# A change to a kernel

A Trainium2 kernel in raw Bass. Each change is traced through the code before it is run; then its result is given, and at the end why.

## The inputs

The reference program's inputs, by name, type and shape:

~~~text
x: float32 [4, 512, 128]
ctx_1024: float32 [4, 32, 128]
mask_BxSxS2_bf1: bool [4, 512, 32]
mask_BxS2_bf1: bool [4, 32]
mask_BxS2_ff1: float32 [4, 32]
L0_xattn_qkv_w: float32 [384, 128]
L0_xattn_qkv_b: float32 [384]
L0_xattn_sa_out_w: float32 [128, 128]
L0_xattn_sa_out_b: float32 [128]
L0_xattn_in_proj_w: float32 [384, 128]
L0_xattn_in_proj_b: float32 [384]
L0_xattn_mha_out_w: float32 [128, 128]
L0_xattn_mha_out_b: float32 [128]
L0_xattn_lin1_w: float32 [512, 128]
L0_xattn_lin1_b: float32 [512]
L0_xattn_lin2_w: float32 [128, 512]
L0_xattn_lin2_b: float32 [128]
L0_xattn_ln1_g: float32 [128]
L0_xattn_ln1_b: float32 [128]
L0_xattn_ln2_g: float32 [128]
L0_xattn_ln2_b: float32 [128]
L0_xattn_ln3_g: float32 [128]
L0_xattn_ln3_b: float32 [128]
L0_ffn_w_switch: float32 [128, 8]
L0_ffn_b_switch: float32 [8]
L0_ffn_w1: float32 [8, 128, 512]
L0_ffn_b1: float32 [8, 512]
L0_ffn_w2: float32 [8, 512, 128]
L0_ffn_b2: float32 [8, 128]
L1_xattn_Wq: float32 [128, 128]
L1_xattn_Wkv: float32 [128, 256]
L1_xattn_Wo: float32 [128, 128]
L1_ffn_slot_query: float32 [1, 16, 128]
L1_ffn_d_Wq: float32 [128, 128]
L1_ffn_d_Wk: float32 [128, 128]
L1_ffn_d_Wv: float32 [128, 128]
L1_ffn_d_Wo: float32 [128, 128]
L1_ffn_d_bq: float32 [128]
L1_ffn_d_bk: float32 [128]
L1_ffn_d_bv: float32 [128]
L1_ffn_d_bo: float32 [128]
L1_ffn_c_Wq: float32 [128, 128]
L1_ffn_c_Wk: float32 [128, 128]
L1_ffn_c_Wv: float32 [128, 128]
L1_ffn_c_Wo: float32 [128, 128]
L1_ffn_c_bq: float32 [128]
L1_ffn_c_bk: float32 [128]
L1_ffn_c_bv: float32 [128]
L1_ffn_c_bo: float32 [128]
L1_ffn_e_ln_g: float32 [16, 128]
L1_ffn_e_ln_b: float32 [16, 128]
L1_ffn_e_W1: float32 [16, 128, 512]
L1_ffn_e_b1: float32 [16, 512]
L1_ffn_e_Wg: float32 [16, 128, 512]
L1_ffn_e_bg: float32 [16, 512]
L1_ffn_e_W2: float32 [16, 512, 128]
L1_ffn_e_b2: float32 [16, 128]
L2_xattn_Wq: float32 [64, 128]
L2_xattn_Wk: float32 [64, 128]
L2_xattn_Wv: float32 [64, 128]
L2_xattn_Wout: float32 [128, 64]
L2_ffn_w_g: float32 [128, 8]
L2_ffn_c_fc: float32 [8, 128, 512]
L2_ffn_c_proj: float32 [8, 512, 128]
L3_xattn_wq: float32 [128, 128]
L3_xattn_bq: float32 [128]
L3_xattn_wk: float32 [128, 128]
L3_xattn_bk: float32 [128]
L3_xattn_wv: float32 [128, 128]
L3_xattn_bv: float32 [128]
L3_xattn_wo: float32 [128, 128]
L3_xattn_bo: float32 [128]
L3_ffn_router_w: float32 [8, 128]
L3_ffn_w1: float32 [8, 128, 256]
L3_ffn_b1: float32 [8, 256]
L3_ffn_w2: float32 [8, 256, 128]
L3_ffn_b2: float32 [8, 128]
~~~

## The kernel

This version passes the check below. Parts that the changes do not touch are left out, as marked.

~~~python
from contextlib import ExitStack
import numpy as np
import concourse.bass as bass
from concourse import mybir
ALU = mybir.AluOpType
ACT = mybir.ActivationFunctionType
AX = mybir.AxisListType
F32 = mybir.dt.float32
BF16 = mybir.dt.bfloat16
F32R = mybir.dt.float32r
U8 = mybir.dt.uint8
U32 = mybir.dt.uint32
P = 128
B = 4
S = 512
D = 128
NK = 32
C = S // P
E = 8
# ... lines 20 to 22 left out
CAP0 = int(0.5 * B * S / E)
CAP2 = int(2 * 1.25 * B * S / E)
# ... lines 25 to 55 left out
SEQ0 = [("stats", None, "x"), ("scale", "xn"), ("fuse",), ("turn", "xn", D, None, None), ("keys",), ("out", "L0so"),
# ... lines 57 to 60 left out
        ("stats", "out", "r"), ("scale", "x3"), ("gain",), ("stats", "x3", "x"), ("scale", "xn"),
        ("turn", "xn", D, None, None), ("router", "wr0"),
        ("count", "m0"), ("invert",)]
SEQ1 = [("stats", "m0", "x", "only"), ("turn", "x", D, None, None), *folded("L1"),
        ("stats", "out2", "x"), ("scale", "xn"), ("turn", "xn", D, None, "CB"), ("project", "Dk"), ("values",),
        ("dscore", 0), ("dscore", 1), ("dnorm",), ("dturn",), ("daverage",)]
SEQ2 = [*attention("CB"), ("out", "CBo"),
        ("stats", "out", "x", "only"), ("turn", "x", D, None, None), *folded("L2"),
        ("stats", "out2", "x", "also"), ("turn", "x", D, None, None), ("router", "wr2"), ("count", "m2"), ("place", "m2"), ("turn", "xs", D, None, None)]
CHOICE = SEQ2.index(("router", "wr2"))
SEQ3 = [("sum",), ("stats", "m2", "x"), ("scale", "xn"), ("turn", "xn", D, None, "L3"), ("project", "L3q"), *attention("L3"),
        ("out", "L3o"), ("stats", "out", "x"), ("scale", "xn"), ("turn", "xn", D, None, None), ("router", "wr3"), ("gap",), ("first",)]
AHEAD = 2 * B
LEAD = 6
BUSY_TURN = (4, 5, 5, 4)
NORM_X3 = 4
# ... lines 77 to 83 stand in the diff
ROW_SCALE = sum(q[0] == "scale" for q in SEQ0) - 1
LAST_TURN = sum(q[0] == "turn" for q in SEQ0 + SEQ1 + SEQ2 + SEQ3) - 1
TURNS_TO_SLOTS = sum(q[0] == "turn" for q in SEQ0 + SEQ1)
ALL_TURNS = [q[1] for q in SEQ0 + SEQ1 + SEQ2 + SEQ3 if q[0] == "turn"]
MIX_TURN = {q[3:]: i for i, q in enumerate(ALL_TURNS) if q.startswith("mix")}
def tiles_of(k):
    return BY_TOKEN[ALL_TURNS[k][3:]] if ALL_TURNS[k].startswith("mix") else tuple(range(B))
def told(k):
    return sum(q not in ("x", "xs") for q in ALL_TURNS[:k])
def turns(k, t):
    return sum(len(tiles_of(i)) for i in range(k)) + sum(i <= t for i in tiles_of(k))
def wavefront(make, seq, late=None, rising=None):
    stages = [make[name](*how) if name in make else None for name, *how in seq]
    for step in range(len(stages) + B - 1):
        order = list(reversed(range(B)))
        if late and 0 <= step - B + 1 < len(seq) and seq[step - B + 1][0] == late:
# ... lines 100 to 149 left out
def constants():
# ... lines 151 to 158 left out
    out[:, slice(*CON_AT["tokid"])] = 2 * S * (np.arange(B * C) // C) + 2 * C * p[:, None] + np.arange(B * C) % C
# ... lines 160 to 178 left out
def build(nc, ins, out):
    ctx = ExitStack()
    with ctx:
# ... lines 182 to 192 left out
        xnR = under("xnR", [P, B, S])
        xn = sb("xn", [P, B * C, D])
        xTR = under("xTR", [P, B, S])
        xT = sb("xT", [P, B, S])
        qTR = under("qTR", [P, B, S])
        qT = sb("qT", [P, B, S])
        bigR = under("bigR", [P, 4, B, S])
        rank_hot = under("rank_hot", [P, B * C, P], BF16)
        big = sb("big", [P, 4, B, S])
# ... lines 202 to 231 left out
        kr = under("kr", [P, NL0])
        kr_w = sb("kr_w", [P, NL0])
# ... lines 234 to 246 left out
        rz = sb("rz", [P, S])
        ring_flat = ring[:, :, :].rearrange("p a b -> p (a b)")
        w3 = moe_w[:, 0:E // 2, :].rearrange("p a (c n) -> p (a c) n", c=2)
        w1_high = {"m2": ring_r[:, :, :].rearrange("p a b -> p (a b)")[:, 0:E * 512].rearrange("p (e n) -> p e n", e=E),
                   "m3": moe_r[:, E // 2:E // 2 + E // 4, :].rearrange("p a (c n) -> p (a c) n", c=4)}
        w1_low = {"m2": moe_r[:, :, 0:512],
# ... lines 253 to 265 left out
        kf_t = xT[:, 0, 0:2 * B * NK]
# ... lines 267 to 285 left out
        have = sb("have", [P, 2 * B * C])
# ... lines 287 to 323 left out
        row_d = nc.dram_tensor("row0", (B * S, D), F32, kind="Internal").ap()
        tok_d = {"m2": nc.dram_tensor("tok2", (E * CAP2, D + 1), F32, kind="Internal").ap()}
        res_d = {"m0": nc.dram_tensor("res0", (B * S, D), F32, kind="Internal").ap(),
                 "m2": nc.dram_tensor("res2", (2 * B * S, D), F32, kind="Internal").ap()}
# ... lines 328 to 336 left out
        ld_m2 = sem("ld_m2")
# ... lines 338 to 345 left out
        gy_mm, gy_sb = sem("gy_mm"), sem("gy_sb")
# ... lines 347 to 374 left out
        kb_ready, kr_ready, b3_in, split = sem("kb_ready"), sem("kr_ready"), sem("b3_in"), sem("split")
        x_high, x_low, low_ready = sem("x_high"), sem("x_low"), sem("low_ready")
        o_var, o_rstd = sem("o_var"), sem("o_rstd")
        slot_mm, slot_rows, slot_zero, e_h, e_silu, ey_use = (
            sem(n) for n in ("slot_mm", "slot_rows", "slot_zero", "e_h", "e_silu", "ey_use"))
        def W(name):
            return sq[:, slice(*SQ_AT[name])]
        def V(name, i=0, n=None):
            lo, hi = COL_AT[name]
            return col[:, lo + i:lo + i + (n or 1)]
        def ROW(name):
            return row[:, slice(*ROW_AT[name])]
        def K(name):
            return con[:, slice(*CON_AT[name])]
        ident = K("ident")
        def bc(ap, shape, axes):
# ... lines 391 to 398 stand in the diff
                "L2": vr[0:64, :, :].rearrange("p b (c k) -> p b c k", c=C)}
        keys_in = V("ctxT", 0, B * NK)
        block = ctx.enter_context(nc.Block())
        def by_expert(ap):
            return ap.rearrange("p (k m) -> p k m", m=QT)[:, :, 0:P].rearrange("p k (j c) -> p k j c", c=32)[:, :, :, 0:B]
        def slot_cols(ap, order):
            return ap.rearrange(f"p (j k b) -> p {order}", j=4, b=B)
        def slot_unit(j):
            i, at = j // 3 % SLOT_BUFS, slice(512 * (j % 3), 512 * (j % 3) + 512)
            if i < RING:
                return ring[:, i, at]
            if i < 2 * RING:
                return moe_w[:, :, :].rearrange("p a b -> p (a b)")[:, 1536 * (i - RING):1536 * (i - RING + 1)][:, at]
            if i == 2 * RING:
                return kv[:, at]
            return kr_w[:, at] if j % 3 < 2 else rz[:, :]
        EY_ALL = 2 * SE // 3 + QK
        PLACED = {"m0": dict(cap=CAP0, eg=2, ranks=1, whole=0), "m2": dict(cap=CAP2, eg=1, ranks=2, whole=1)}
        for a in PLACED.values():
            a["nb"] = a["cap"] // P
            a["n"] = E - a["whole"]
            a["steps"] = a["cap"] // P
            a["groups"] = a["n"] // a["eg"]
# ... lines 422 to 427 stand in the diff
            return big[:, 2:4, t, :].rearrange("p g (c n) -> p g c n", c=C)[:, :, c, :]
        def moe_load(sp, name, w, F, done):
            for e in range(E):
                sp.dma_start(w[:, e, 0:F], ins[name + "w1"][e]).then_inc(done, 16)
                sp.dma_start(w[:, e, F:2 * F].rearrange("p (c n) -> p c n", n=D),
                             ins[name + "w2"][e].rearrange("(c p) n -> p c n", p=P)).then_inc(done, 16)
        whole_low = kr[:, :].rearrange("p (a n) -> p a n", a=2)
        whole_y = xn
# ... lines 436 to 442 stand in the diff
        @block.sync
        def _(sp):
            for t in range(B):
                sp.dma_start(x[:, C * t:C * t + C, :], ins["x"][t].rearrange("(c p) d -> p c d", p=P)).then_inc(ld_x[t], 16)
            sp.dma_start(row[:, 0:ROW_1], ins["row"][:, 0:ROW_1].to_broadcast([P, ROW_1])).then_inc(ld_r0, 16)
            sp.dma_start(sq[:, SQ_AT["L0q"][0]:SQ_AT["L0o"][1]], ins["sq"][:, SQ_AT["L0q"][0]:SQ_AT["L0o"][1]]).then_inc(ld_w, 16)
            sp.dma_start(row[:, ROW_1:], ins["row"][:, ROW_1:].to_broadcast([P, ROW_N - ROW_1])).then_inc(ld_r, 16)
            sp.dma_start(neg_in, ins["neg"]).then_inc(ld_r, 16)
            sp.dma_start(sq[:, SQ_AT["L0o"][1]:], ins["sq"][:, SQ_AT["L0o"][1]:]).then_inc(ld_w2, 16)
            sp.dma_start(wout2[:, :], ins["wout2"]).then_inc(ld_w2, 16)
            moe_load(sp, "m0", moe_w, 512, ld_m0)
            sp.wait_ge(zeroed, 1)
            for name, a in PLACED.items():
                nb = E * a["nb"]
                if name == "m2":
                    sp.dma_start(tok_d[name].rearrange("(p b) d -> p b d", b=nb), bc(zero[:, :], [P, nb, D + 1], [1])).then_inc(cleared, 16)
# ... lines 459 to 478 left out
            def rows_away():
                for t in range(B):
                    sp.wait_ge(tok_ready, 4 * told(ROW_TURN) + t + 1)
                    sp.wait_ge(tok_act, 4 * ROW_SCALE + t + 1)
                    sp.dma_start(row_d[t * S:(t + 1) * S, :].rearrange("(c p) d -> p c d", p=P), xn[:, C * t:C * t + C, :]).then_inc(rows_eb_out, 16)
            def placed_traffic(name, k):
                a = PLACED[name]
                g0 = PLACED["m0"]["groups"]
                if name == "m2":
                    sp.wait_ge(sent, SENT)
                for g in range(a["groups"] if name == "m2" else 0):
                    if g >= 2:
                        sp.wait_ge(gT_s, g0 + g - 1)
                    rows = slice((a["whole"] + g) * a["gb"] * P, (a["whole"] + g + 1) * a["gb"] * P)
# ... lines 493 to 496 left out
                for t in range(B):
                    if name == "m0":
                        sp.dma_start(yg0[:, C * t:C * t + C, :], res_d[name][t * S:(t + 1) * S, :].rearrange("(c p) d -> p c d", p=P)).then_inc(back[t], 16)
                    else:
                        sp.dma_start(yg[:, t, :, :, :].rearrange("p k c d -> p (k c) d"),
                                     res_d[name][2 * t * S:2 * (t + 1) * S, :].rearrange("(p a) d -> p a d", p=P)).then_inc(back[t], 16)
            for q in range(RING):
                slot_load(q)
            rows_away()
            placed_traffic("m0", 0)
            for q in range(RING, SLOT_BUFS):
                slot_load(q)
            sp.wait_ge(att_ready, B)
            sp.dma_start(eb1, ins["eb1"]).then_inc(rows_eb_out, 16)
            sp.dma_start(ebg, ins["ebg"]).then_inc(rows_eb_out, 16)
            for q in range(SLOT_BUFS, SE):
                sp.wait_ge(ey_use, q - SLOT_BUFS + 1)
                slot_load(q)
# ... lines 515 to 520 stand in the diff
                sp.dma_start(out[t].rearrange("(c p) d -> p c d", p=P), x[:, C * t:C * t + C, :]).then_inc(rows_eb_out, 16)
            sp.wait_ge(rows_eb_out, EB_IN + 16 * B)
        @block.tensor
        def _(pe):
            mm = nc.tensor.matmul
            n = dict(turn=0, proj=0, smax=0, att=0, blk=0, g=0, h=0, normed=0, after_average=0, mix=0, raw=0)
            source = {"xn": xn, "xs": xs, "x": x}
            wq = {"L0q": W("L0q"), "Dk": W("Dk"), "CBq": W("CBq"), "L3q": W("L3q")}
            wout = {"L0so": W("L0v"), "L0o": W("L0o"), "CBo": W("CBo"), "L3o": W("L3o")}
            wr = {k: W(k) for k in ("wr0", "wr2", "wr3")}
            def turn(src, width, affine, fold):
                k = n["turn"]
                n["turn"] += 1
                mixes = src.startswith("mix")
                n["raw"] += src == "x"
                tok, raw_k = told(k), n["raw"]
                normed = None if n["after_average"] or mixes or src == "x" else n["normed"] - 1
                n["after_average"] = 0
                def stage(t):
# ... lines 540 to 545 left out
                    elif src != "xs":
# ... lines 547 to 559 left out
            def project(name):
# ... lines 561 to 564 left out
                def stage(t):
                    pe.wait_ge(xT_ready, turns(k, t))
                    mm(ps[2 * t + 1][0:width, :], w, xT[:, t, :], start=True, stop=True).then_inc(proj_mm, 1)
                return stage
            def out_tokens(name):
# ... lines 570 to 573 left out
                def stage(t):
# ... lines 575 to 580 left out
                    for c in range(C):
                        last = mm(ps[2 * t + 1][:, cols(c)], xT[0:width, t, cols(c)], w, start=True, stop=True)
                    last.then_inc(out_mm, 1)
                return stage
            def up(f):
                k, blk = n["turn"] - 1, n["blk"]
                n["blk"] += 1
                def stage(t):
# ... lines 589 to 593 left out
                    mm(ps[2 * t + 1 - f % 2][:, :], W("L0l1")[:, cols(f)], xT[:, t, :], start=True, stop=True).then_inc(blk_mm[t], 1)
# ... lines 595 to 685 left out
            def fscore(name):
                k, R = n["turn"] - 1, ATT[name]["R"]
                n["smax"] += 1
                def stage(t):
                    pe.wait_ge(xT_ready, turns(k, t))
                    pe.wait_ge(f_sb, 3)
                    for q in range(C):
                        c = chunk_at(name, q)
                        last = mm(ps[2 * t + 1][:, R * q:R * (q + 1)], xT[:, t, cols(c)], KF[name][:, t, :], start=True, stop=True)
# ... lines 695 to 710 left out
            def router(name):
                k = n["turn"] - 1
                n["normed"] += name == "wr2"
                def stage(t):
# ... lines 715 to 717 left out
                    for c in range(C):
                        last = mm(ps[2 * t + 1][:, c * E:(c + 1) * E], xT[:, t, cols(c)], wr[name], start=True, stop=True)
                    last.then_inc(lg_mm, 1)
                return stage
            def values():
                k = n["turn"] - 1
                def stage(t):
                    pe.wait_ge(xT_ready, turns(k, t))
                    for c in range(C):
                        last = mm(ps[2 * t][:, cols(c)], xT[:, t, cols(c)], W("Dv"), start=True, stop=True)
# ... lines 728 to 758 left out
            def count(name):
                k = 0 if name == "m0" else 1
                def stage(t):
                    pe.wait_ge(oh_ready, 4 * k + t + 1)
                    if name == "m0" and t == 0:
# ... lines 764 to 825 left out
            def fold_weights():
# ... lines 827 to 835 left out
                mm(ps[5][:, P:P + E], rz[:, 0:P], W("wr2"), start=True, stop=True).then_inc(f_mm, 1)
# ... lines 837 to 841 left out
                last.then_inc(f_mm, 1)
            def count_second():
                nb = B * C
                for c in range(nb):
                    mm(ps[1][:, 0:(nb + 1) * E], ones[:, :], bc(oh[:, c, :], [P, nb + 1, E], [1]), start=c == 0, stop=False)
                pe.wait_ge(oh_ready, 2 * B + 1)
                o = ps[1][:, E:(nb + 1) * E]
                mm(o, tri[:, :], oh[:, nb:2 * nb, :].rearrange("p a b -> p (a b)"), start=False, stop=False)
                for c in range(nb - 1):
                    last = mm(o[:, (c + 1) * E:], ones[:, :], bc(oh[:, nb + c, :], [P, nb - 1 - c, E], [1]),
                              start=False, stop=c == nb - 2)
                last.then_inc(cum_mm, 1)
            def keep_busy(bank, times):
                for _ in range(times):
                    mm(bank[:, :], ones[:, :], bc(tri[:, :], [P, C, P], [1]), start=True, stop=True)
            def product(o, high, low, x_high_, x_low_):
# ... lines 858 to 864 stand in the diff
                def hidden(t):
                    pe.wait_ge(low_ready, t + 1)
                    for f in range(4):
                        if t >= 1:
                            pe.wait_ge(h_act, n["h"] - 3)
                        product(ps[2 + f][:, :], w1_high["m2"][:, 0, cols(f)], w1_low["m2"][:, 0, cols(f)],
                                qTR[:, t, :], whole_low[:, t % 2, :])
                        n["h"] += 1
# ... lines 873 to 888 stand in the diff
                a = PLACED[name]
                nb, gb, eg, N = a["nb"], a["gb"], a["eg"], a["N"]
                if name == "m2":
                    pe.wait_ge(idx_ready, 2 * B)
                    pe.wait_ge(x_high, 1)
                    count_second()
                if name == "m0":
                    mm(ps[2][:, 0:SLOTS], W("Dq"), V("sqT", 0, SLOTS), start=True, stop=True).then_inc(dq_mm, 1)
                    fold_weights()
                if name == "m2":
                    whole_expert(loaded)
                    pe.wait_ge(idx_ready, 2 * B + 1)
                for att in prepares:
                    prepare(att, keys_in)
                if name == "m2":
                    pe.wait_ge(sent, SENT)
                    keep_busy(ps[7], BUSY // 2 + 2)
                g0, h0 = n["g"], n["h"]
                pe.wait_ge(loaded, 32 * E)
                if name == "m2":
                    pe.wait_ge(split, 8)
                def turn_group(g):
                    if name == "m2":
# ... lines 912 to 916 left out
                    for b in range(gb):
                        last = nc.tensor.transpose(ps[b // 4][:, cols(b % 4)], xg[:, g % 2, b * (D + 1):b * (D + 1) + D] if name == "m2" else xg0[:, g * gb + b, :], ident)
                    last.then_inc(gT_m, 1)
                    n["g"] += 1
                def hidden(i, between=None):
                    g, e = i // eg, i + a["whole"]
                    pe.wait_ge(gT_s, g0 + g + 1)
                    at = (i % eg) * a["cap"]
                    if name == "m0" and i == 0:
                        pe.wait_ge(qblk_ready, 1)
                    for f in range(4):
                        if name == "m0" and i == 0 and f == 3:
                            pe.wait_ge(f_sb, 2)
                        if name == "m2" and i == 0 and f == 2:
                            turn_group(1)
                        for j in range(a["pieces"]):
                            u = n["h"] - h0
                            if u >= 4:
                                pe.wait_ge(h_act, n["h"] - 3)
                            tokens = slice(at + j * N, at + (j + 1) * N)
                            if name == "m2":
                                high, low = w1_high[name][:, e, cols(f)], w1_low[name][:, e, cols(f)]
                                product(ps[2 + u % 4][:, 0:N], high, low, xg_high[:, g % 2, tokens], xg_low[:, g % 2, tokens])
                            else:
                                mm(ps[2 + u % 4][:, 0:N], moe_w[:, e, cols(f)], xgT[:, g % 2, tokens],
                                   start=True, stop=True).then_inc(h_mm, 1)
                            n["h"] += 1
                        if between:
                            between(f)
                    if i % eg == eg - 1 and g + 2 < a["groups"]:
                        turn_group(g + 2)
                    return n["h"]
                def results(i, units, blocks=range(nb)):
                    e = i + a["whole"]
                    pe.wait_ge(h_act, units)
                    for b in blocks:
                        q = i * nb + b
                        if q >= 2 or name == "m2":
                            pe.wait_ge(gy_sb, done0[name] + q - 1)
                        o = ps[6 + q % 2][:, cols(0)]
                        for f in range(4):
                            last = mm(o, hid[:, i % 2, f, cols(b)], moe_w[:, e, 512 + P * f:512 + P * f + P],
                                      start=f == 0, stop=f == 3 and bias is None)
                        if bias is not None:
                            last = mm(o, ident[0:E, e:e + 1].to_broadcast([E, P]), bias[:, :], start=False, stop=True)
                        last.then_inc(gy_mm, 1)
                turn_group(0)
                units = hidden(0)
                if name == "m0":
                    turn_group(1)
                early = a["n"] - 2 if name == "m2" else a["n"]
                for i in range(early):
                    nxt = hidden(i + 1) if i + 1 < a["n"] else None
                    results(i, units)
                    units = nxt
                if name == "m0":
                    fold_values()
                else:
                    between = lambda f: results(early, units, (range(0, 2), range(2, 4), range(4, nb), ())[f])
                    results(early + 1, hidden(early + 1, between))
# ... lines 977 to 991 left out
            def mixture(w, F, loaded, bias):
                FC = F // P
                units = list(mix_units)
                def hidden(i):
                    e, t = divmod(i, B)
                    for f in range(FC):
                        pe.wait_ge(h_act, n["h"] - 5)
                        mix_product(e, t, f, ps[(i * FC + f) % 6][:, :])
                    return n["h"]
                def outputs(i):
# ... lines 1002 to 1004 left out
                    elif i >= 2:
# ... lines 1006 to 1016 left out
                def bias_rows(tiles):
                    pe.wait_ge(gT_sb, 1)
                    for t in tiles:
# ... lines 1020 to 1024 left out
                pe.wait_ge(loaded, 32 * E)
                for i in range(B, LEAD):
                    units.append(hidden(i))
                pe.wait_ge(h_act, units[B - 1])
                for i in range(E * B):
                    if i == B:
                        bias_rows((0, 1))
                        units.append(hidden(i + LEAD))
# ... lines 1033 to 1036 left out
                    if i != B and i + LEAD < E * B:
                        units.append(hidden(i + LEAD))
            def slot_experts():
# ... lines 1040 to 1055 left out
                for i in range(2 * SE):
# ... lines 1057 to 1061 left out
                    elif i % 3 == 2:
# ... lines 1063 to 1068 left out
                pe.wait_ge(qR_ready, 2 * B)
                for k in range(QK):
                    w = [unit(2 * SE + 4 * k + j) for j in range(4)]
                    for f in range(4):
                        for j in range(4):
                            last = mm(ps[5][quad(j), 0:D], uTm[:, f, quad(4 * k + j)], w[j][:, cols(f)],
                                      start=k == 0 and f == 0, stop=k == QK - 1 and f == 3)
                    last.then_inc(ey_use, 1)
                pe.wait_ge(slot_rows, 5)
                nc.tensor.transpose(ps[7][:, 0:P], orow[:, :], ident).then_inc(slot_mm, 1)
                pe.wait_ge(slot_rows, 6)
                prepare("CB", oT[:, :, :].rearrange("p b s -> p (b s)"))
            wavefront(make, SEQ0)
            placed("m0", 0, ld_m0, b2m0, [])
            pe.wait_ge(gy_st[1], stores("m0", PLACED["m0"]["n"] // 2))
            keep_busy(ps[2], BUSY - 4)
            wavefront(make, SEQ1)
# ... lines 1086 to 1091 stand in the diff
        @block.scalar
        def _(act):
            A = nc.scalar.activation
            n = dict(turn=0, proj=0, blk=0, h=0, moe=0, norm=0, scale=0, smax=0)
            def turn(src, width, affine, fold):
                k = n["turn"]
                n["turn"] += 1
                def stage(t):
                    if t not in tiles_of(k):
                        return
                    act.wait_ge(turned, turns(k, t))
                    if affine:
                        A(xT[:, t, :], ps[2 * t][:, :], ACT.Identity, bias=V("b" + affine), scale=V("g" + affine)).then_inc(xT_ready, 1)
                    elif src == "soft":
                        A(big[:, 0, t, 256:256 + P * width], ps[2 * t][:, 0:P * width], ACT.Identity).then_inc(xT_ready, 1)
                    elif src == "xs":
                        A(xT[:, t, :], ps[2 * t + 1][:, :], ACT.Identity).then_inc(xT_ready, 1)
                        A(qTR[:, t, :], ps[2 * t + 1][:, :], ACT.Identity).then_inc(x_high, 1)
                    else:
                        A(xT[:, t, :], ps[2 * t][:, :], ACT.Identity).then_inc(xT_ready, 1)
# ... lines 1112 to 1189 left out
                a = ATT[name]
                if name == "CB":
                    for t in range(B):
                        act.wait_ge(kb_ready, B * KV[name] + t + 1)
                        A(KR[name][0:a["PD"], t, :], KB[name][0:a["PD"], t, :], ACT.Identity).then_inc(kr_ready, 1)
                    return
                act.wait_ge(kb_ready, B * KV[name] + B)
                A(KR[name][0:a["PD"], :, :], KB[name][0:a["PD"], :, :], ACT.Identity).then_inc(kr_ready, B)
            def keys():
                def stage(t):
                    if t == B - 1:
                        round_keys("L0")
                return stage
            make = dict(stats=stats, scale=scale, turn=turn, project=project, prob=prob, up=up, dscore=dscore, dturn=dturn, score=counted, fscore=counted, fsoft=fsoft, router=router)
            make["keys"] = keys
            def chances():
# ... lines 1206 to 1214 stand in the diff
                        A(hid[:, t % 2, f, 0:S], ps[2 + f][:, :], fn).then_inc(h_act, 1)
                        n["h"] += 1
            def placed(name, k, fn, bias):
                a = PLACED[name]
                for i in range(a["n"]):
                    e = i + a["whole"]
                    if name == "m2" and i == 2:
                        round_keys("L3")
                    if i >= 2 or name == "m2":
                        act.wait_ge(gy_mm, done0[name] + (a["steps"] * (i - 1) if i else -1))
                    for f in range(4):
                        for j in range(a["pieces"]):
                            u = n["h"] - units0[name]
                            act.wait_ge(h_mm, n["h"] + 1)
                            A(hid[:, i % 2, f, j * a["N"]:(j + 1) * a["N"]], ps[2 + u % 4][:, 0:a["N"]], fn,
                              bias=V(bias, e * 4 + f) if bias else 0.0).then_inc(h_act, 1)
                            n["h"] += 1
            def mix_unit(e, t, f):
                act.wait_ge(h_mm, n["h"] + 1)
                bank = ps[2 * t + f] if e == 0 else ps[(2 * (e * B + t) + f) % 6]
                A(big[:, 2 * (e % 2) + f, t, :], bank[:, :], ACT.Gelu, bias=V("m3b1", 2 * e + f)).then_inc(h_act, 1)
# ... lines 1236 to 1251 left out
            act.dma_start(con[:, :], ins["con"]).then_inc(ld_c, 16)
            act.dma_start(sq[:, 0:SQ_AT["L0so"][1]], ins["sq"][:, 0:SQ_AT["L0so"][1]]).then_inc(ld_vo, 16)
            act.dma_start(col[:, :], ins["col"]).then_inc(ld_c, 16)
            act.wait_ge(minus_half, 1)
            A(early[:, :], half[:, 0:1], ACT.Identity)
            act.wait_ge(ld_c, 32)
            wavefront(make, SEQ0)
            placed("m0", 0, ACT.Relu, "m0b1")
            wavefront(make, SEQ1)
            queries = project("CBq")
            for t in range(B):
                queries(t)
            act.wait_ge(e_h, 1)
            A(eu, uu, ACT.Silu).then_inc(e_silu, 1)
            act.wait_ge(e_h, 2)
            A(eg, gg, ACT.Silu).then_inc(e_silu, 1)
# ... lines 1268 to 1275 stand in the diff
        @block.vector
        def _(dve):
            v = nc.vector
            n = dict(chain=0, out=0, smax=0, att=0, lg=0, norm=0, fold=0, two=0, mix=0, soft=0, raw=0)
            nb = B * C
            def link(i):
                n["chain"] += 1
                i.then_inc(dve_chain, 1)
                dve.wait_ge(dve_chain, n["chain"])
            def chunks(t):
                return slice(C * t, C * t + C)
            def stats(added, dst, raw=None):
                n["norm"] += 1
                n["raw"] += bool(raw)
                fold, out_k, raw_k = n["fold"], n["out"], n["raw"]
                if added in ("out", "out2", "m2"):
                    n["out"] += 1
                d = r if dst == "r" else x
                def stage(t):
# ... lines 1295 to 1310 left out
                    elif added == "out2":
# ... lines 1312 to 1316 left out
                    elif added == "x3":
# ... lines 1318 to 1321 left out
                    elif added == "m2":
                        dve.wait_ge(out_mm, 4 * out_k + t + 1)
                        link(v.tensor_tensor(x[:, tt, :], x[:, tt, :], ps[2 * t][:, :].rearrange("p (c d) -> p c d", c=C), ALU.add))
                    elif added:
# ... lines 1326 to 1392 left out
            def mix(name):
# ... lines 1394 to 1411 left out
                def stage(t):
# ... lines 1413 to 1418 left out
                    link(v.reciprocal(rz[:, :], ps[2 * t + 1][:, :]))
                    dve.wait_ge(av_mm, 4 * att + t + 1)
                    v.tensor_tensor(xT[:, t, :], ps[2 * t][:, :], rz[:, :], ALU.mult).then_inc(tok_ready, 1)
                return stage
            def router(name):
                k = n["lg"]
                n["lg"] += 1
                def stage(t):
# ... lines 1427 to 1431 left out
                    elif name == "wr3":
# ... lines 1433 to 1484 left out
            def count(name):
                k = 0 if name == "m0" else 1
                def stage(t):
                    dve.wait_ge(cum_mm, 4 * k + t + 1)
                    counted = ps[2 * t][:, 0:C * E].rearrange("p (c e) -> p c e", e=E)
                    if name == "m2":
# ... lines 1491 to 1507 left out
            def prepared(name):
# ... lines 1509 to 1514 left out
                o, i_ = kts[0:a["PD"], 0:B * a["nk"]], ps[kb_][0:a["PD"], 0:B * a["nk"]]
                b = {"L0": "L0bk", "L3": "L3bk", "CB": "CBbk"}.get(name)
                if b:
                    v.tensor_scalar(o, i_, V(b), None, ALU.add).then_inc(k_sb, 1)
                else:
                    v.tensor_copy(o, i_).then_inc(k_sb, 1)
                dve.wait_ge(v_mm, k + 1)
                RB, PD = a["RB"], a["PD"]
                o = vr[0:RB, :, 0:PD]
                i_ = ps[vb_][0:RB, 0:B * PD].rearrange("p (b d) -> p b d", b=B)
                b = {"L0": "L0mvb", "L3": "L3vb", "CB": "CBvb"}.get(name)
                if b:
                    v.tensor_tensor(o, i_, bc(ROW(b)[0:RB, :], [RB, B, PD], [1]), ALU.add).then_inc(v_sb, 1)
                else:
                    v.tensor_copy(o, i_).then_inc(v_sb, 1)
# ... lines 1530 to 1552 left out
            def up(f):
                if f != 1:
                    return None
                def stage(t):
                    if t == 0:
# ... lines 1558 to 1560 left out
                        v.tensor_scalar(rz[:, 0:P], ident, -1.0 / D, None, ALU.add)
# ... lines 1562 to 1597 left out
            def set_masks():
                dve.wait_ge(ld_s, 16 * (6 + 4))
                for i_ in range(2):
                    v.tensor_scalar(madd_t[:, :, 2 * i_:2 * i_ + 2, :],
                                    mask_tok[:, :, :].rearrange("p (t j i) k -> p t i j k", j=2, i=2)[:, :, i_, :, :], -1.0, BIG, ALU.add, ALU.mult)
                v.tensor_scalar(madd2[:, :, :], mask2[:, :, :], -1.0, BIG, ALU.add, ALU.mult)
                v.tensor_scalar(m3c[:, :], mask3c[:, :], -1.0, 1e4, ALU.add, ALU.mult)
                v.tensor_copy(row0_r[:, :], ident[:, 0:1])
                v.tensor_scalar(m3r[:, :, :], mask3[:, :, :], -1.0, 1e4 / ATT["L3"]["scale"], ALU.add, ALU.mult).then_inc(set_up, 1)
            def second_largest(normed=True):
                v.scalar_tensor_tensor(out=lg2[:, :, :], in0=oh[:, 0:nb, :], scalar=-BIG, in1=lg[:, :, :],
                                       op0=ALU.mult, op1=ALU.add)
                i = v.tensor_tensor(ga[:, :, :], lg[:, :, :], bc(gm[:, :], [P, nb, E], [2]), ALU.subtract)
                n["two"] += 1
                if normed:
                    i.then_inc(gate_e, 1)
                else:
                    link(i)
            def whole_low_of(t):
                dve.wait_ge(x_high, t + 1)
                if t >= 2:
# ... lines 1619 to 1625 stand in the diff
                nb_, gb_, eg = a["nb"], a["gb"], a["eg"]
                g0 = 0 if name == "m0" else PLACED["m0"]["groups"]
                def group(g):
                    dve.wait_ge(gT_m, g0 + g + 1)
                    if g >= 2:
                        dve.wait_ge(h_mm, units0[name] + 4 * a["pieces"] * eg * (g - 1))
                    for j in range(0, gb_, 4):
                        m = min(4, gb_ - j)
                        piece = slice(j * P, (j + m) * P)
                        if name == "m2":
                            link(v.tensor_copy(xg_high[:, g % 2, piece], ps[j // 4][:, 0:m * P]))
                            v.tensor_tensor(xg_low[:, g % 2, piece], ps[j // 4][:, 0:m * P], xg_high[:, g % 2, piece].bitcast(F32),
                                            ALU.subtract)
                        else:
                            i = v.tensor_copy(xgT[:, g % 2, piece], ps[j // 4][:, 0:m * P])
                    if name == "m2":
                        number = xg[:, g % 2, 0:gb_ * (D + 1)].rearrange("p (b d) -> p b d", d=D + 1)[:, :, D]
                        at = 40 + (a["whole"] + g) * gb_
                        link(v.tensor_scalar(dest_f[:, g % 2, :], K("pos"), first_n[:, g + 1:g + 2], float(C), ALU.is_ge, ALU.mult))
                        i = v.tensor_tensor(dest[:, at:at + gb_], dest_f[:, g % 2, :], number, ALU.add)
                    i.then_inc(gT_s, 1)
                group(0)
                group(1)
                for i_ in range(a["n"]):
                    g = i_ // eg
# ... lines 1651 to 1657 stand in the diff
                            i = v.tensor_scalar(diagonal(j), ident, wgt[:, j:j + 1], None, ALU.mult)
                        link(i)
                    if name == "m0":
                        for c in range(2 * i_, 2 * i_ + 2):
                            i = v.scalar_tensor_tensor(out=x[:, c, :], in0=xn[:, c, :], scalar=drop[:, c:c + 1], in1=x[:, c, :],
                                                       op0=ALU.mult, op1=ALU.add)
                        link(i)
                    if i_ >= 2 or k:
                        dve.wait_ge(gy_st[i_ % 2], stores(name, i_ // 2))
                    for b in range(nb_):
                        q = i_ * nb_ + b
                        dve.wait_ge(gy_mm, done0[name] + q + 1)
                        v.tensor_copy(ysb[:, i_ % 2, cols(b)], ps[6 + q % 2][:, cols(0)]).then_inc(gy_sb, 1)
            def fetched(name, t):
                dve.wait_ge(back[t], 16)
                tt = chunks(t)
# ... lines 1674 to 1699 left out
            evacuate("m0", 0)
# ... lines 1701 to 1741 left out
            link(v.tensor_tensor(lg2[:, :, :], oh[:, 0:nb, :], oh[:, nb:2 * nb, :], ALU.add))
            whole_low_of(0)
            whole_low_of(1)
            dve.wait_ge(gate_ep, 1)
            dve.wait_ge(cum_mm, 2 * B + 1)
            v.tensor_copy(first_n[:, :], ps[1][:, 0:E])
            places(ps[1][:, E:(nb + 1) * E].rearrange("p (c e) -> p c e", e=E), slice(nb, 2 * nb), CAP2, "base2")
            link(v.tensor_tensor(lg2[:, :, :], lg2[:, :, :], ga[:, :, :], ALU.mult))
            link(v.tensor_reduce(gs[:, :], lg2[:, :, :], AX.X, ALU.add))
            link(v.reciprocal(gs[:, :], gs[:, :]))
            link(v.tensor_tensor(lg2[:, :, :], lg2[:, :, :], bc(gs[:, :], [P, nb, E], [2]), ALU.mult))
            for k in range(2):
                kk = slice(nb * k, nb * (k + 1))
                link(v.tensor_tensor(gb[:, kk, :], gb[:, kk, :], lg2[:, :, :], ALU.mult))
            link(v.tensor_reduce(wgt[:, :], gb[:, :, :], AX.X, ALU.add))
            link(v.tensor_tensor(have[:, 0:nb], gb[:, 0:nb, 0], gb[:, nb:2 * nb, 0], ALU.add))
# ... lines 1758 to 1767 stand in the diff
            first_largest(lg[:, :, :], oh[:, 0:nb, :], slice(0, nb))
            dve.wait_ge(oh_ready, 2 * B + 2)
            second_largest()
            dve.wait_ge(gate_e, n["two"])
            first_largest(lg2[:, :, :], oh[:, nb:2 * nb, :], slice(0, nb))
            dve.wait_ge(oh_ready, 2 * B + 3)
            link(v.tensor_tensor(lg2[:, :, :], oh[:, 0:nb, :], oh[:, nb:2 * nb, :], ALU.add))
            dve.wait_ge(gate_ep, 2)
            link(v.tensor_reduce(gs[:, :], ga[:, :, :], AX.X, ALU.add))
            link(v.reciprocal(gs[:, :], gs[:, :]))
            link(v.tensor_tensor(ga[:, :, :], ga[:, :, :], bc(gs[:, :], [P, nb, E], [2]), ALU.mult))
            link(v.tensor_tensor(lg2[:, :, :], lg2[:, :, :], ga[:, :, :], ALU.mult))
            link(v.tensor_reduce(gs[:, :], lg2[:, :, :], AX.X, ALU.add))
            link(v.tensor_scalar(gs[:, :], gs[:, :], 1e-9, None, ALU.add))
            link(v.reciprocal(gs[:, :], gs[:, :]))
            v.tensor_tensor(gate[:, :, :], lg2[:, :, :], bc(gs[:, :], [P, nb, E], [2]), ALU.mult).then_inc(gate_ready, 1)
# ... lines 1784 to 1789 left out
        def _(pool):
# ... lines 1791 to 1794 left out
            def link(i):
                n["chain"] += 1
                i.then_inc(pool_chain, 1)
                pool.wait_ge(pool_chain, n["chain"])
# ... lines 1799 to 1852 left out
            def maxima(name):
                if name not in ("CB", "L3"):
                    return None
                mix, w, width, loaded = ("m2", moe_w, 512, ld_m2) if name == "CB" else ("m3", w3, 256, ld_m3)
                def stage(t):
                    if t == 0:
                        pool.wait_ge(loaded, 32 * E)
# ... lines 1860 to 1867 left out
            def fscore(name):
                if name != "L2":
                    return None
                return lambda t: split_expert("m2", moe_w, 512, E // 2 + t)
            def router(name):
# ... lines 1873 to 1875 left out
                def stage(t):
                    pool.wait_ge(x_high, B + t + 1)
                    g_.tensor_tensor(xnR[:, t, :], xT[:, t, :], qTR[:, t, :].bitcast(F32), ALU.subtract).then_inc(x_low, 1)
                return stage
            def count(name):
# ... lines 1881 to 1886 left out
                return stage if name == "m0" else place(name)
            def gather():
                pool.wait_ge(rows_ready, 1)
                pool.wait_ge(rows_eb_out, 16 * B)
                for e in range(E):
                    g_.indirect_dma_start(out=xg0[:, e, :], out_offset=None, in_=row_d,
                                          in_offset=bass.IndirectOffsetOnAxis(ap=rows_at[:, e:e + 1], axis=0), bounds_check=B * S - 1,
# ... lines 1894 to 1896 left out
            def send(name, j):
                g_.indirect_dma_start(out=tok_d[name], out_offset=bass.IndirectOffsetOnAxis(ap=to_slot[:, j:j + 1], axis=0),
                                      in_=xs[:, j % (B * C), :], in_offset=None, bounds_check=E * PLACED[name]["cap"] - 1,
                                      oob_is_err=False).then_inc(sent, 16)
            def place(name):
                k = 0 if name == "m0" else 1
                xs_scaled = n["scale"] - 1
                if name == "m0":
# ... lines 1905 to 1964 left out
            def deliver(name, seen):
                a = PLACED[name]
                for i in range(a["n"]):
                    for b in range(a["nb"]):
                        pool.wait_ge(gy_sb, done0[name] + i * a["nb"] + b + 1)
                        at = (40 if seen else 0) + (i + a["whole"]) * a["nb"] + b
                        g_.indirect_dma_start(out=res_d[name], out_offset=bass.IndirectOffsetOnAxis(ap=dest[:, at:at + 1], axis=0),
                                              in_=ysb[:, i % 2, cols(b)], in_offset=None, bounds_check=a["ranks"] * B * S - 1,
# ... lines 1973 to 1982 left out
            deliver("m0", 0)
# ... lines 1984 to 1997 left out
            for j in range(B * C, 2 * B * C):
                send("m2", j)
            pool.wait_ge(sent, SENT)
            by_heads("L3")
            deliver("m2", 1)
            wavefront(make, SEQ3)
def kernel(**inputs):
# ... lines 2005 to 2064 left out
    out = nc.dram_tensor("out_x", (B, S, D), F32, kind="ExternalOutput").ap()
    build(nc, ins, out)
    got = _run(nc, [arrays], core_ids=[0])
    return got.results[0]["out_x"]
~~~

## The check

Each version is built for the chip and then run in the instruction-level simulator with its race detector on. The run must end, and the outputs must be finite and agree with the reference within bounds. A version can fail by a data race, a semaphore race, a deadlock, NaN or inf, wrong values, a read of memory that it has not written, or a refusal by the build. The simulator fills memory that was never written with NaN and refuses most reads of bytes that still belong to an earlier tile.

## Change 1, to the kernel above

~~~diff
--- before.py
+++ after.py
@@ -77,7 +77,7 @@
 X3_SCALE = [q for q in SEQ0 if q[0] == "scale"].index(("scale", "x3"))
 ACT_SHARE = 2
 BUSY = 14
-BUSY_RETURN = 40
+BUSY_RETURN = 8
 EB_IN = 16 * (B + 2)
 SENT = 16 * (2 * B * C + 2)
 ROW_TURN = sum(q[0] == "turn" for q in SEQ0) - 1
@@ -391,8 +391,8 @@
             for i in axes:
                 ap = ap.unsqueeze(i)
             return ap.to_broadcast(shape)
-        units0 = {"m0": 0, "whole": 4 * E, "m2": 4 * E + C * B}
-        done0 = {"m0": 0, "whole": E, "m2": E + B}
+        units0 = {"m0": 0, "whole": 4 * E, "m2": 4 * E + C * (B - 1)}
+        done0 = {"m0": 0, "whole": E, "m2": E + B - 1}
         cols = lambda c: slice(P * c, P * c + P)
         KV = {"L0": 0, "CB": 1, "L3": 2}
         vf_t = {"L1": rep[:, :, :].rearrange("p b (c h k) -> p b c h k", c=2, h=2),
@@ -422,6 +422,7 @@
             a["gb"] = a["nb"] * a["eg"]
             a["pieces"] = 1 if a["cap"] <= 512 else 2
             a["N"] = a["cap"] // a["pieces"]
+        done0["last"] = done0["m2"] + PLACED["m2"]["n"] * PLACED["m2"]["nb"]
         def soft(name, t):
             return big[:, 0, t, 0:C * ATT[name]["R"]].rearrange("p (c h k) -> p c h k", c=C, h=ATT[name]["H"])
         def probs_T(t, c):
@@ -436,7 +437,7 @@
         def diagonal(j):
             if j < 24:
                 return ring_flat[:, E * 512 + B * D + P * j:E * 512 + B * D + P * (j + 1)]
-            return kr_w[:, S + P * (j - 24):S + P * (j - 23)] if j < 28 else rz[:, P * (j - 28):P * (j - 27)]
+            return xT[:, B - 1, P * (j - 24):P * (j - 23)] if j < 28 else rz[:, P * (j - 28):P * (j - 27)]
         def stores(name, experts):
             before = 0 if name == "m0" else 16 * PLACED["m0"]["nb"] * E // 2
             return before + 16 * PLACED[name]["nb"] * experts
@@ -515,6 +516,7 @@
             sp.wait_ge(ey_use, EY_ALL)
             moe_load(sp, "m2", moe_w, 512, ld_m2)
             placed_traffic("m2", 1)
+            sp.wait_ge(gy_mm, done0["last"] + 1)
             moe_load(sp, "m3", w3, 256, ld_m3)
             for t in range(B):
                 sp.wait_ge(y_used, E * B + t + 1)
@@ -858,7 +860,7 @@
                 mm(o, high, x_high_, start=True, stop=False)
                 mm(o, high, x_low_, start=False, stop=False)
                 mm(o, low, x_high_, start=False, stop=True).then_inc(h_mm, 1)
-            def whole_expert(loaded):
+            def whole_expert(loaded, late=False):
                 pe.wait_ge(loaded, 32 * E)
                 pe.wait_ge(split, 8)
                 pe.wait_ge(x_high, B)
@@ -873,16 +875,21 @@
                     return n["h"]
                 def results(t, units):
                     pe.wait_ge(h_act, units)
-                    if t >= 2:
+                    if t == B - 1:
+                        pe.wait_ge(gy_sb, done0["last"] - 1)
+                    elif t >= 2:
                         pe.wait_ge(gy_sb, done0["whole"] + t - 1)
                     for c in range(C):
                         for f in range(4):
                             last = mm(ps[6 + t % 2][:, cols(c)], hid[:, t % 2, f, cols(c)], moe_w[:, 0, 512 + P * f:512 + P * f + P],
                                       start=f == 0, stop=f == 3)
                     last.then_inc(gy_mm, 1)
+                if late:
+                    results(B - 1, hidden(B - 1))
+                    return
                 units = hidden(0)
-                for t in range(B):
-                    nxt = hidden(t + 1) if t + 1 < B else None
+                for t in range(B - 1):
+                    nxt = hidden(t + 1) if t + 2 < B else None
                     results(t, units)
                     units = nxt
             def placed(name, k, loaded, bias, prepares):
@@ -1086,6 +1093,7 @@
             slot_experts()
             wavefront(make, SEQ2, None, CHOICE)
             placed("m2", 1, ld_m2, None, ["L3"])
+            whole_expert(ld_m2, True)
             keep_busy(ps[2], BUSY_RETURN)
             wavefront(make, SEQ3)
             mixture(w3, 256, ld_m3, b2_blocks)
@@ -1206,9 +1214,11 @@
                 act.wait_ge(gate_e, n["moe"] + 1)
                 A(ga[:, :, :], ga[:, :, :], ACT.Exp).then_inc(gate_ep, 1)
                 n["moe"] += 1
-            def whole_expert(fn):
-                for t in range(B):
-                    if t >= 2:
+            def whole_expert(fn, tiles):
+                for t in tiles:
+                    if t == B - 1:
+                        act.wait_ge(gy_mm, done0["last"] - PLACED["m2"]["nb"])
+                    elif t >= 2:
                         act.wait_ge(gy_mm, done0["whole"] + t - 1)
                     for f in range(4):
                         act.wait_ge(h_mm, n["h"] + 1)
@@ -1268,8 +1278,9 @@
             round_keys("CB")
             wavefront(make, SEQ2, None, CHOICE)
             chances()
-            whole_expert(ACT.Gelu)
+            whole_expert(ACT.Gelu, range(B - 1))
             placed("m2", 1, ACT.Gelu, None)
+            whole_expert(ACT.Gelu, (B - 1,))
             wavefront(make, SEQ3)
             chances()
             mixture()
@@ -1619,7 +1630,7 @@
                     dve.wait_ge(h_mm, units0["whole"] + C * (t - 1))
                 v.tensor_tensor(whole_low[:, t % 2, :], xT[:, t, :], qTR[:, t, :].bitcast(F32), ALU.subtract).then_inc(low_ready, 1)
             def whole_out(t):
-                dve.wait_ge(gy_mm, done0["whole"] + t + 1)
+                dve.wait_ge(gy_mm, done0["last"] + 1 if t == B - 1 else done0["whole"] + t + 1)
                 v.tensor_copy(whole_y[:, chunks(t), :], ps[6 + t % 2][:, :].rearrange("p (c d) -> p c d", c=C)).then_inc(gy_sb, 1)
             def evacuate(name, k):
                 a = PLACED[name]
@@ -1651,7 +1662,7 @@
                     if i_ % eg == eg - 1 and g + 2 < a["groups"]:
                         group(g + 2)
                     if name == "m2":
-                        for c in range(nb * i_ // a["n"], nb * (i_ + 1) // a["n"]):
+                        for c in range((nb - C) * i_ // a["n"], (nb - C) * (i_ + 1) // a["n"]):
                             i = v.scalar_tensor_tensor(out=x[:, c, :], in0=whole_y[:, c, :], scalar=have[:, c:c + 1], in1=x[:, c, :],
                                                        op0=ALU.mult, op1=ALU.add)
                         for j in range(2 * nb * i_ // a["n"], 2 * nb * (i_ + 1) // a["n"]):
@@ -1758,10 +1769,16 @@
             whole_low_of(2)
             whole_out(0)
             whole_low_of(3)
-            for t in range(1, B):
+            for t in range(1, B - 1):
                 whole_out(t)
             prepared("L3")
             evacuate("m2", 1)
+            whole_out(B - 1)
+            dve.wait_ge(gy_sb, done0["last"] + 1)
+            for c in range(nb - C, nb):
+                i = v.scalar_tensor_tensor(out=x[:, c, :], in0=whole_y[:, c, :], scalar=have[:, c:c + 1], in1=x[:, c, :],
+                                           op0=ALU.mult, op1=ALU.add)
+            link(i)
             v.tensor_tensor(b2_blocks, bc(b2m3[:, :], [P, C, D], [1]), bc(K("chunk"), [P, C, D], [2]), ALU.mult)
             wavefront(make, SEQ3, "mix")
             dve.wait_ge(lg_read, B)
~~~

### Trace

1. Hunks, in order.
 - `BUSY_RETURN` 40 to 8: filler matmuls on `ps[2]`.
 - `units0["m2"]` 48 to 44; `done0["m2"]` 12 to 11. These are bases for `h_mm`, `gy_mm` and `gy_sb`.
 - `done0["last"]` is new: 11 + 7*5 = 46 (CAP2 = 640, nb = 5, n = 7, pieces 2, N = 320).
 - `diagonal(24..27)` moves from `kr_w[:, 512:1024]` to `xT[:, 3, :]`.
 - sync waits `gy_mm` 47 before the m3 load.
 - PE `whole_expert` does tiles 0..2, and tile 3 on a late call after `placed("m2")`.
 - ACT is split the same way, using `hid[:, 1]`.
 - DVE: `whole_out(3)` moves after `evacuate("m2")`; the `x` update for chunks 12..15 moves with it.

2. Do the counts agree? `h_mm` and `h_act`: m0 gives 32, whole tiles 0..2 give 12 (44), m2 gives 7*8 = 56 (100), late tile 4 (104). The old total was 32+16+56 = 104, so later absolute counts are unchanged. `gy_mm` and `gy_sb`: 8, then 11, then 46, then 47, as before in total. PE, ACT and DVE each place tile 3 last, so the order of increments matches.

3. Early whole tiles. `whole_low_of(3)` waits `h_mm` 32+4*2 = 40, which is hidden(1); PE still issues hidden(0..2), so it opens. The loop `range(B - 1)`: t=0 runs hidden(1), t=1 runs hidden(2), t=2 has `t + 2 < B` false. results(2) waits `gy_sb` 9, so tile 0 has left bank 6. Correct.

4. Parity changed: does m2 block q=0 overwrite tile 2? Tile 2 is in bank 6 and leaves at `gy_sb` 11; q=0 also uses bank 6 and waits `done0["m2"] + 0 - 1` = 10. That count alone is one short. However, m2 `hidden(0)` comes first and has `pe.wait_ge(gT_s, g0 + g + 1)`. DVE raises that in `group(0)`, after `whole_out(2)`, `prepared("L3")` and linked operations in the same queue. The Trainium skill's PSUM page states that VectorE's queue is strict FIFO, and the linked operations wait on `dve_chain`. Tile 2 is out before q=0 is written. For q=1, bank 7 held tile 1 (count 10) and the wait is 11. For q=2 the wait is 12, the evacuation of q=0.

5. Same question for `hid`: m2 i=0 writes `hid[:, 0]`, read by results(2), which ends at `gy_mm` 11, but ACT waits `done0 - 1` = 10. Again one short. ACT also waits `h_mm` 45, from a matmul issued after results(2). The Trainium skill's TensorE page says MATMULs start and complete in program order, so that increment covers those reads. i=1 waits 11 and reuses `hid[:, 1]` of tile 1. i=2 waits 16, all five blocks of i=0. No race.

6. What waits went away before `prepare("L3")`? hidden(3) and results(3) no longer precede it, so `low_ready` 4 and `gy_sb` 10 are not known there. Bank 1, read by `places`, is already free: hidden(2) needs `low_ready` 3, and `whole_low_of(2)` follows `places` on DVE. `keep_busy(ps[7])` overwrites tile 1's bank; the lines of `prepare` are left out. In the old order tile 3 sat there at that point, evacuated by DVE just before `prepared("L3")`, and tile 1 now leaves earlier in that same queue.

7. Late tile on PE. hidden(3), f=0 waits `h_act` 97; bank 2 was last u=52, unit index 96. Free. f=1..3 follow alike. results(3) waits `h_act` 104 and `gy_sb` 45. q=33, the last in bank 7, leaves at 11+33+1 = 45. Correct. q=34 lies in bank 6.

8. Late tile on ACT: the wait is `gy_mm` 46-5 = 41, which is 11+6*5, the end of i=5, last user of `hid[:, 1]`. Does this block? PE reaches 46 before the late call without needing late ACT work. DVE's `whole_out(3)` waits `gy_mm` 47 after its 35 evacuations. There is no cycle. `keep_busy(ps[2], 8)` follows results(3), whose `h_act` wait ended the ACT reads of `ps[2]`.

9. Do tile 3's operands survive? `whole_low[:, 1]` is `kr[:, 512:1024]` if NL0 is 1024, the old home of diagonals 24..27; that explains their move. `round_keys("L3")` runs at i=2, before the old diagonals at i_=5 and 6, so L3's rounded keys could not live in that half. The weights `moe_w[:, 0]` and `w1_low` are held by `sp.wait_ge(gy_mm, done0["last"] + 1)`. `qT[:, 3, :]` is next written in `SEQ3`, behind PE.

10. New bytes `xT[:, 3, :]`: DVE writes diagonals 24..27 at i_=5 (22..26) and i_=6 (27..31). The printed earlier reader is `whole_low_of(3)`, DVE itself. The late matmul reads `qTR`, not `xT`. In `SEQ3`, `turn` for t=3 rewrites `xT[:, 3]` at step 6 while diagonals 24..27 (rank 1, tile 2) belong to `sum` at step 2. ACT waits `turned`, from a later PE instruction, so the reads are complete. The view is F32 and 128 columns wide, like the others.

11. The `x` updates: `12*i_//7` gives 0..1 first, 5..6 at i_=3, 10..12 last, so chunks 0..11. Chunks 12..15 follow `dve.wait_ge(gy_sb, 47)`, so `xn` is written before the read, and `link(i)` precedes `stats`. `b2_blocks` is written after that, with the late tile finished.

12. Does the row return hit a late operand? `placed_traffic("m2", 1)` fills `yg` before the new sync wait, perhaps during the late tile. `yg` takes 4*2*4*128 = 4096 floats; `w1_high["m2"]` is also 4096 floats of `ring`. The definitions of `yg`, `hid` and `xg` are left out, so an overlap cannot be shown.

13. Weighing: every printed count closes, and the two that are one short are covered by FIFO order on DVE and PE. The riskiest new access is the late read of expert 0's weights, closed by `sp.wait_ge(gy_mm, done0["last"] + 1)`; the placement of `yg` stays open as a possible data race. The forecast is a pass.

Verdict before the run: it passes the check (chance of passing: 66 in 100).

### Result

The version passed the check. It also gave the right result on a Trainium2 chip.

## Why change 1 passed

A near version read memory that it had not written, or went out of bounds:

~~~text
RuntimeError: Attempt to read data for sbuf tensor kr (id: 38) accessed memory that's potentially conflicting with
  - kr_w (line 183, 
~~~

From that version to this one:

~~~diff
--- before.py
+++ after.py
@@ -438,5 +438,5 @@
             if j < 24:
                 return ring_flat[:, E * 512 + B * D + P * j:E * 512 + B * D + P * (j + 1)]
-            return kr_w[:, S + P * (j - 24):S + P * (j - 23)] if j < 28 else rz[:, P * (j - 28):P * (j - 27)]
+            return xT[:, B - 1, P * (j - 24):P * (j - 23)] if j < 28 else rz[:, P * (j - 28):P * (j - 27)]
         def stores(name, experts):
             before = 0 if name == "m0" else 16 * PLACED["m0"]["nb"] * E // 2
~~~

The place that could most easily have broken is the low half of tile 3. `whole_low_of(3)` writes `whole_low[:, 3 % 2, :]`, the second half of `kr`. The tensor engine reads it only in the late call, after all seven `m2` experts. Meanwhile `evacuate("m2", 1)` writes diagonals 22 to 26 at `i_` = 5 and 27 to 31 at `i_` = 6. The late `hidden(3)` comes after them.

With `kr_w[:, S + P * (j - 24):...]`, diagonals 24 to 27 fill columns 512 to 1023 of `kr_w`, the bytes that `kr` lies over, before that read. The line `return xT[:, B - 1, P * (j - 24):P * (j - 23)] if j < 28` keeps tile 3's operand whole.

The near version differs in that line alone. Its message names a read of `kr` conflicting with `kr_w`; the message is cut off, so the reading instruction is likely the `product` of the late tile, not named by it. The rule comes from the message and the check: the simulator refuses most reads, under the old tensor, of bytes rewritten under another.

In the kernel before the change, the diagonals were safe in `kr_w`: all four tiles were multiplied, and `whole_out(3)` waited on `gy_mm`, before `evacuate` began. In `xT[:, 3]`, the last printed reader before the diagonals is `whole_low_of(3)`, earlier on the same vector queue.

The trace in hindsight. The forecast was right. Step 9 decided it: it saw that `whole_low[:, 1]` is "the old home of diagonals 24..27", and step 10 checked the new bytes. The counts recompute: 104, 47, 97, 45 and 41 all hold. Step 13 has "The riskiest new access is the late read of expert 0's weights"; the near run shows that a read of `kr` could fail as well, kept right by the `xT` line, which step 13 does not name; no run shown drops the `sp.wait_ge`. Step 11's "0..1 first, 5..6 at i_=3, 10..12 last" gives the bounds of `range` with the end excluded: the chunks are 0, then 5, then 10 and 11, and its total, chunks 0..11, holds. Step 6 rested on the left-out `prepare` for bank 7, and step 9's remark on L3's keys is an inference from the old kernel's order, since `KR` is left out. Step 12 left `yg` open. The pass shows no race for bank 7 or `yg` in the simulator, and the chip run gave right values.

To carry over. When a matrix product is moved later, list every buffer that its operands share by alias with other names, and check each write under those names between the operand's last write and the new read.
